# Prologue load placement: small parameter loads moved to the Activation queue, late-use weight and bias loads issued after the first row-RMS step on Pool

A Trainium2 kernel in raw Bass, reviewed for correctness before it was run.

## The reference

~~~python
import numpy as np
import jax
import jax.numpy as jnp
def _softmax(x, axis=-1):
    return jax.nn.softmax(x, axis=axis)
def _gelu(x):
    return jax.nn.gelu(x, approximate=True)
def _silu(x):
    return jax.nn.silu(x)
def _sigmoid(x):
    return jax.nn.sigmoid(x)
def _layernorm(x, axis=-1, eps=1e-05):
    m = jnp.mean(x, axis=axis, keepdims=True)
    v = jnp.var(x, axis=axis, keepdims=True)
    return (x - m) / jnp.sqrt(v + eps)
def _scatter_add(tgt, idx, src, axis=0):
    return tgt.at[idx].add(src)
def _segment_sum(src, seg, n):
    return jax.ops.segment_sum(src, seg, n)
kernel_name = 'mk_cond_resid_d2_seqx_r4_60f772'
def setup_inputs(seed: int=0):
    np.random.seed(seed)
    _w = jnp.asarray
    def _rec_inputs():
        import jax
        import jax.numpy as jnp
        _rk = jax.random.key(seed)
        x = -0.0003929 + 0.9999 * jax.random.normal(jax.random.fold_in(_rk, 1), (4, 512, 512), jnp.float32)
        _lenS = 512 - jax.random.randint(jax.random.fold_in(_rk, 7), (4,), 0, max(1, 512 // 4) + 1, jnp.int32)
        _lenS2 = 512 - jax.random.randint(jax.random.fold_in(_rk, 8), (4,), 0, max(1, 512 // 4) + 1, jnp.int32)
        cond_2048 = 0.00782532 + 1.00527 * jax.random.normal(jax.random.fold_in(_rk, 11), (4, 512), jnp.float32)
        return (x, cond_2048)
    x, cond_2048 = _rec_inputs()
    def _L0_cond_setup():
        import jax, jax.numpy as jnp
        import numpy as np
        HEADS = 16
        EPS = 1e-06
        def _rms_norm(x, g):
            xf = x.astype(jnp.float32)
            y = xf * jax.lax.rsqrt(jnp.mean(xf * xf, axis=-1, keepdims=True) + EPS)
            return y.astype(x.dtype) * g
        key = jax.random.key(seed)
        ks = jax.random.split(key, 6)
        b, n, dim, emb_dim = (4, 512, 512, 512)
        d_head = dim // HEADS
        return {'x': jax.random.normal(ks[0], (b, n, dim), jnp.float32), 'emb': jax.random.normal(ks[1], (b, 1, emb_dim), jnp.float32), 'W_emb': jax.random.normal(ks[2], (emb_dim, 2 * dim), jnp.float32) * emb_dim ** (-0.5), 'b_emb': jnp.zeros((2 * dim,), jnp.float32), 'g_norm': jnp.ones((dim,), jnp.float32), 'W_qkv': jax.random.normal(ks[3], (dim, 3 * dim), jnp.float32) * dim ** (-0.5), 'g_q': jnp.ones((d_head,), jnp.float32), 'g_k': jnp.ones((d_head,), jnp.float32), 'W_out': jax.random.normal(ks[4], (dim, dim), jnp.float32) * dim ** (-0.5)}
    _L0_cond_all = _L0_cond_setup()
    _L0_cond_in = {k: v for k, v in _L0_cond_all.items() if k in ('W_emb', 'b_emb', 'g_norm', 'W_qkv', 'g_q', 'g_k', 'W_out')}
    del _L0_cond_all
    def _L1_cond_setup():
        import jax, jax.numpy as jnp
        import numpy as np
        B, T, D = (16, 128, 512)
        key = jax.random.key(seed)
        k0, k1, k2, k3 = jax.random.split(key, 4)
        scale = 1.0 / np.sqrt(D)
        return {'initial_state': jax.random.normal(k0, (B, D), jnp.float32), 'inputs': jax.random.normal(k1, (B, T, D), jnp.float32), 'W_ih': jax.random.normal(k2, (D, 3 * D), jnp.float32) * scale, 'W_hh': jax.random.normal(k3, (D, 3 * D), jnp.float32) * scale, 'b_ih': jnp.zeros((3 * D,), jnp.float32), 'b_hh': jnp.zeros((3 * D,), jnp.float32)}
    _L1_cond_all = _L1_cond_setup()
    _L1_cond_in = {k: v for k, v in _L1_cond_all.items() if k in ('W_ih', 'W_hh', 'b_ih', 'b_hh')}
    del _L1_cond_all
    return {'x': x, 'cond_2048': cond_2048, 'L0_cond_W_emb': _L0_cond_in['W_emb'], 'L0_cond_b_emb': _L0_cond_in['b_emb'], 'L0_cond_g_norm': _L0_cond_in['g_norm'], 'L0_cond_W_qkv': _L0_cond_in['W_qkv'], 'L0_cond_g_q': _L0_cond_in['g_q'], 'L0_cond_g_k': _L0_cond_in['g_k'], 'L0_cond_W_out': _L0_cond_in['W_out'], 'L1_cond_W_ih': _L1_cond_in['W_ih'], 'L1_cond_W_hh': _L1_cond_in['W_hh'], 'L1_cond_b_ih': _L1_cond_in['b_ih'], 'L1_cond_b_hh': _L1_cond_in['b_hh']}
def reference(x, cond_2048, L0_cond_W_emb, L0_cond_b_emb, L0_cond_g_norm, L0_cond_W_qkv, L0_cond_g_q, L0_cond_g_k, L0_cond_W_out, L1_cond_W_ih, L1_cond_W_hh, L1_cond_b_ih, L1_cond_b_hh):
    import jax
    import jax.numpy as jnp
    def _L0_cond_ref(x, emb, W_emb, b_emb, g_norm, W_qkv, g_q, g_k, W_out):
        import jax, jax.numpy as jnp
        import numpy as np
        HEADS = 16
        EPS = 1e-06
        def _rms_norm(x, g):
            xf = x.astype(jnp.float32)
            y = xf * jax.lax.rsqrt(jnp.mean(xf * xf, axis=-1, keepdims=True) + EPS)
            return y.astype(x.dtype) * g
        b, n, dim = x.shape
        h = HEADS
        d = dim // h
        scale_shift = emb @ W_emb + b_emb
        scale, shift = jnp.split(scale_shift, 2, axis=-1)
        xn = _rms_norm(x, g_norm) * (1.0 + scale) + shift
        qkv = xn @ W_qkv
        qkv = qkv.reshape(b, n, 3, h, d)
        q, k, v = jnp.moveaxis(qkv, 2, 0)
        q = jnp.swapaxes(q, 1, 2)
        k = jnp.swapaxes(k, 1, 2)
        v = jnp.swapaxes(v, 1, 2)
        q = _rms_norm(q, g_q)
        k = _rms_norm(k, g_k)
        logits = jnp.einsum('bhqd,bhkd->bhqk', q, k) * d ** (-0.5)
        attn = jax.nn.softmax(logits, axis=-1)
        o = jnp.einsum('bhqk,bhkd->bhqd', attn, v)
        o = jnp.swapaxes(o, 1, 2).reshape(b, n, dim)
        return o + o @ W_out
    def _L1_cond_ref(initial_state, inputs, W_ih, W_hh, b_ih, b_hh):
        import jax, jax.numpy as jnp
        import numpy as np
        B, T, D = (16, 128, 512)
        def cell(h, x):
            gi = x @ W_ih + b_ih
            gh = h @ W_hh + b_hh
            i_r, i_z, i_n = jnp.split(gi, 3, axis=-1)
            h_r, h_z, h_n = jnp.split(gh, 3, axis=-1)
            r = jax.nn.sigmoid(i_r + h_r)
            z = jax.nn.sigmoid(i_z + h_z)
            n = jnp.tanh(i_n + r * h_n)
            h_new = (1.0 - z) * n + z * h
            return (h_new, h_new)
        xs = jnp.swapaxes(inputs, 0, 1)
        _, hs = jax.lax.scan(cell, initial_state, xs)
        return jnp.swapaxes(hs, 0, 1)
    x = x + _L0_cond_ref(x, cond_2048[:, None, :], L0_cond_W_emb, L0_cond_b_emb, L0_cond_g_norm, L0_cond_W_qkv, L0_cond_g_q, L0_cond_g_k, L0_cond_W_out)
    x = x + _L1_cond_ref(cond_2048, x, L1_cond_W_ih, L1_cond_W_hh, L1_cond_b_ih, L1_cond_b_hh)
    return x
_drawn_inputs = setup_inputs
def setup_inputs(seed=0):
    import zlib
    import numpy as np
    out = dict(_drawn_inputs(seed))
    spreads = {'L0_cond_b_emb': (0.0, 0.1),
     'L0_cond_g_norm': (1.0, 0.2),
     'L0_cond_g_q': (1.0, 0.6),
     'L0_cond_g_k': (1.0, 0.6),
     'L1_cond_b_ih': (0.0, 0.309),
     'L1_cond_b_hh': (0.0, 0.496)}
    factors = {}
    for name, (base, spread) in spreads.items():
        noise = np.random.default_rng([zlib.crc32(name.encode()), seed]).standard_normal(out[name].shape)
        drawn = base * np.exp(spread * noise) if base else spread * noise
        out[name] = jnp.asarray(drawn.astype(out[name].dtype))
    for name, factor in factors.items():
        out[name] = (out[name] * factor).astype(out[name].dtype)
    return out
~~~

## The kernel before

This version passed the check below.

~~~python
from contextlib import ExitStack
import concourse.bass as bass
from concourse import mybir
ALU = mybir.AluOpType
ACT = mybir.ActivationFunctionType
F32 = mybir.dt.float32
AX_X = mybir.AxisListType.X
P = 128
B, T, D = 4, 512, 512
HEADS = 16
DH = D // HEADS
KT = D // P
TT = T // P
G = HEADS // 4
EPS = 1e-6
BLK = P // B
QD = 32
N_TILES = G * TT
N_QUADS = G * TT
LAG = 6
N_SLOTS = N_QUADS + LAG + 1
OUT_STEP = BLK - 1
def attention_gru_kernel(nc, x, cond, W_emb, b_emb, g_norm, W_qkv, g_q, g_k, W_out,
                         W_ih, W_hh, b_ih, b_hh, out):
    with ExitStack() as ctx:
        def sb(name, shape):
            return ctx.enter_context(nc.sbuf_tensor(name, shape, F32))
        def sem(name):
            return ctx.enter_context(nc.semaphore(name))
        wqkv = sb("wqkv", [P, KT, 3 * D])
        wout = sb("wout", [P, KT, D])
        wih = sb("wih", [P, KT, 3 * D])
        whh = sb("whh", [P, KT, 3 * D])
        ident = sb("ident", [P, P])
        gq = sb("gq", [P, 4])
        gk_s = sb("gk_s", [P, 1])
        condT = sb("condT", [P, KT, B])
        bembT = sb("bembT", [P, 2 * KT])
        gnT = sb("gnT", [P, KT])
        mod_all = sb("mod_all", [P, B, 2 * KT])
        mod_b = sb("mod_b", [P, 2 * KT])
        brz = sb("brz", [P, 2 * D])
        binT = sb("binT", [P, KT])
        x1T = sb("x1T", [P, KT, B, T])
        wemb = x1T[:].rearrange("p k b t -> p (k b t)")[:, 0:KT * 2 * D].rearrange("p (k n) -> p k n", k=KT)
        xb = sb("xb", [P, TT, D])
        xr = sb("xr", [P, TT, D])
        xnT = sb("xnT", [P, KT, T])
        xT = sb("xT", [P, KT, T])
        ssq = sb("ssq", [P, TT])
        ms = sb("ms", [P, TT])
        half_neg = sb("half_neg", [P, 8])
        rstd = sb("rstd", [P, TT])
        sq = sb("sq", [P, 2, 2 * P])
        embT = sq[:, 0, :]
        qk_ss = sb("qk_ss", [P, 2, 8])
        qk_ms = sb("qk_ms", [P, 2, 8])
        qk_rs = sb("qk_rs", [P, 2, 8])
        qn = sb("qn", [P, 2, 2 * P])
        qkT = sb("qkT", [P, 2, 2, T])
        q_head = sb("q_head", [P, 2, 4, P])
        v_sb = sb("v_sb", [P, G, TT, P])
        probs = sb("probs", [P, 4, T])
        probsT = sb("probsT", [P, 4, TT, P])
        negmax = sb("negmax", [P, 2, 4])
        sums = sb("sums", [P, 2, 4])
        recip = sb("recip", [P, 4])
        rexp = sb("rexp", [P, P])
        rT_sb = sb("rT_sb", [P, 2, T])
        oT = sb("oT", [P, G, T])
        xr_flat = xr[:].rearrange("p a b -> p (a b)")
        xb_flat = xb[:].rearrange("p a b -> p (a b)")
        gi = xr_flat[:, 0:3 * D]
        brz2 = gi[:, 0:2 * D]
        x1_blk = xb_flat[:, 0:D].rearrange("p (c r) -> p c r", c=KT)
        out_blk = xb_flat[:, D:2 * D].rearrange("p (u r) -> p u r", r=BLK)
        out_full = xb_flat[:, 2 * D:3 * D]
        out_rows = xr_flat[:, 3 * D:4 * D]
        gi_nT = xb_flat[:, 3 * D:4 * D].rearrange("p (t u) -> p t u", t=BLK)
        state = sb("state", [P, 2, KT * B])
        qT = sb("qT", [P, P])
        gate_cols = lambda ap, g, j: ap.rearrange("p (g c j x) -> p g c j x", c=KT, j=4, x=QD)[:, g, :, j, :]
        t_r = sb("t_r", [P, 16])
        t_z = sb("t_z", [P, 16])
        n_new = sb("n_new", [P, 16])
        w_n = sb("w_n", [P, 16])
        n_plus_h = sb("n_plus_h", [P, 16])
        h_minus_n = sb("h_minus_n", [P, 16])
        z_part = sb("z_part", [P, 16])
        wait_mark = sb("wait_mark", [P, 1])
        ps = ctx.enter_context(nc.psum_tensor("ps", [P, 8, 512], F32))
        SC, PO, PJ, PM = (0, 1, 2, 3), 4, (5, 6), 7
        pj = lambda n: SC[n] if n < 4 else PJ[n % 2]
        X_BANKS = (PO, PJ[0], PJ[1], PM)
        RQ, Z, RV, ZT, GR, GZ, GN, PH = range(8)
        rT_ps = ps[:, RV, 0:P]
        v_ps = ps[:, RV, P:P + 16]
        zT_ps = ps[:, ZT, 0:P]
        (ld_cond, ld_emb, ld_wqkv, ld_wout, ld_wih, ld_whh, ld_bias, ld_bias2, ld_x, ld_g, st_out) = (
            sem(n) for n in ("ld_cond", "ld_emb", "ld_wqkv", "ld_wout", "ld_wih", "ld_whh", "ld_bias", "ld_bias2",
                             "ld_x", "ld_g", "st_out"))
        s = {n: sem(n) for n in (
            "ident_zero", "ident_ready", "emb_done", "bemb1", "gn_ready", "pm_zero", "embT_done", "mod_ready", "gk_ready",
            "ssq_done", "rstd_done", "modb_ready", "xr_ready", "xn_ps", "xnT_dve", "xnT_act", "x_ps",
            "xT_ready", "out_sent", "pool_waited",
            "proj_done", "sq_done", "ss_done", "recip_done", "half_ready", "gq_zero", "qhead_ready", "ms_done", "qkms_done", "qkrs_done", "qn_done", "tqk_done", "qkT_ready",
            "s_done", "max_done", "exp_done", "pt_done", "ptev_dve", "ptev_act",
            "rexp_done", "rtr_done", "r_ready", "pv_done", "oT_ready", "ox_ready", "y_done", "x1_ready",
            "brz_ready",  "x1blk_ready", "gi_done", "gi_ready", "gin_ready", "inject_done",
            "outblk_done", "outT_done", "outrow_ready", "outfull_ready",
            "rq_done", "z_done", "rT_done", "qT_done", "zT_done",  "w_done", "v_done",
            "sd_done", "zp_done", "h_ready", "tr_done", "tz_done", "n_done")}
        b4 = lambda ap: ap.rearrange("p (c b) -> p c b", b=B)
        from_block = lambda ap: ap.rearrange("p (c r) -> p c r", r=QD)[:, :, 0:B]
        block = ctx.enter_context(nc.Block())
        @block.sync
        def _(sp):
            nat = lambda w: w.rearrange("(k p) n -> p k n", p=P)
            sp.dma_start(xb[:], x[0].rearrange("(t p) f -> p t f", p=P)).then_inc(ld_x, 16)
            sp.dma_start(wemb, nat(W_emb)).then_inc(ld_emb, 16)
            for k in range(KT):
                sp.dma_start(condT[:, k, :], cond[:, P * k:P * k + P].rearrange("b p -> p b"),
                             allow_slow_non_contiguous=True).then_inc(ld_cond, 16)
            sp.dma_start(bembT[:], b_emb.rearrange("(k p) -> p k", p=P), allow_slow_non_contiguous=True).then_inc(ld_cond, 16)
            sp.dma_start(gnT[:], g_norm.rearrange("(k p) -> p k", p=P), allow_slow_non_contiguous=True).then_inc(ld_cond, 16)
            sp.wait_ge(s["gq_zero"], 1)
            for hh in range(4):
                sp.dma_start(gq[QD * hh:QD * hh + QD, hh:hh + 1], g_q.rearrange("(d o) -> d o", o=1)).then_inc(ld_g, 16)
                sp.dma_start(gk_s[QD * hh:QD * hh + QD, :], g_k.rearrange("(d o) -> d o", o=1)).then_inc(ld_g, 16)
            with sp.Fori(0, B) as b:
                sp.wait_ge(s["xT_ready"], sp.snap(b * KT + KT))
                sp.dma_start(xb[:], x[bass.ds((b + 1) % B, 1), :, :].rearrange("o (t p) f -> p (o t) f", p=P)).then_inc(ld_x, 16)
            sp.wait_ge(s["xr_ready"], (B + 1) * TT)
            sp.dma_start(brz2, b_hh[0:2 * D].partition_broadcast(P)).then_inc(ld_bias2, 16)
            sp.dma_start(gi[:, 2 * D:3 * D], b_hh[2 * D:3 * D].partition_broadcast(P)).then_inc(ld_bias2, 16)
            with sp.Fori(0, T // BLK) as m:
                sp.wait_ge(s["outrow_ready"], sp.snap(m + 3))
                for b in range(B):
                    sp.dma_start(out[b, bass.ds(m * BLK, BLK), :], out_rows[BLK * b:BLK * b + BLK, :]).then_inc(st_out, 16)
                sp.wait_ge(st_out, sp.snap(m * (16 * B) + 16 * B))
                sp.sem_inc(s["out_sent"], 1)
            sp.wait_ge(st_out, 16 * B * T // BLK)
        @block.gpsimd
        def _(pool):
            def await_on_pool(semaphore, value):
                pool.wait_ge(semaphore, value)
                pool.sem_inc(s["pool_waited"], 1)
            nc.gpsimd.memset(gq[:], 0.0).then_inc(s["gq_zero"], 1)
            nc.gpsimd.memset(ident[:], 0.0).then_inc(s["ident_zero"], 1)
            pool.wait_ge(s["ident_zero"], 1)
            nc.gpsimd.affine_select(out=ident[:], in_=ident[:], compare_op=ALU.not_equal, fill=1.0, base=0,
                                    pattern=[[-1, P]], channel_multiplier=1).then_inc(s["ident_ready"], 1)
            nc.gpsimd.memset(half_neg[:], -0.5).then_inc(s["half_ready"], 1)
            pool.dma_start(wqkv[:], W_qkv.rearrange("(k p) n -> p k n", p=P)).then_inc(ld_wqkv, 16)
            pool.dma_start(wout[:], W_out.rearrange("(k p) n -> p k n", p=P)).then_inc(ld_wout, 16)
            pool.dma_start(wih[:], W_ih.rearrange("(k p) n -> p k n", p=P)).then_inc(ld_wih, 16)
            pool.dma_start(whh[:], W_hh.rearrange("(k p) n -> p k n", p=P)).then_inc(ld_whh, 16)
            pool.dma_start(binT[:], b_ih[2 * D:3 * D].rearrange("(k p) -> p k", p=P),
                           allow_slow_non_contiguous=True).then_inc(ld_bias, 16)
            pool.dma_start(brz[:], b_ih[0:2 * D].partition_broadcast(P)).then_inc(ld_bias, 16)
            def separate_heads(b, m):
                if 0 <= m < N_QUADS:
                    g, q = divmod(m, TT)
                    if q == 0:
                        await_on_pool(s["qkT_ready"], pool.snap(b * N_TILES + (TT * g + TT)))
                    if m >= 2:
                        await_on_pool(s["s_done"], pool.snap(b * (4 * N_QUADS) + 4 * (m - 1)))
                    nc.gpsimd.tensor_tensor(q_head[:, m % 2], qkT[:, g % 2, 0, P * q:P * q + P].unsqueeze(1).broadcast_to([P, 4, P]),
                                            gq[:].unsqueeze(2).broadcast_to([P, 4, P]), ALU.mult).then_inc(s["qhead_ready"], 1)
            def rms_of_rows(batch):
                await_on_pool(s["ssq_done"], pool.snap(batch + 1))
                nc.gpsimd.tensor_scalar(ms[:], ssq[:], D * EPS, None, ALU.add).then_inc(s["ms_done"], 1)
                await_on_pool(s["ms_done"], pool.snap(batch + 1))
                nc.gpsimd.tensor_tensor(rstd[:], ms[:], half_neg[:, 0:TT], ALU.pow).then_inc(s["rstd_done"], 1)
            pool.wait_ge(ld_g, 128)
            pool.wait_ge(s["half_ready"], 1)
            rms_of_rows(0)
            with pool.Fori(0, B) as b:
                for n in range(N_TILES):
                    n1 = pool.snap(b * N_TILES + (n + 1))
                    await_on_pool(s["ss_done"], n1)
                    nc.gpsimd.tensor_scalar(qk_ms[:, n % 2], qk_ss[:, n % 2], DH * EPS, None, ALU.add).then_inc(s["qkms_done"], 1)
                    await_on_pool(s["qkms_done"], n1)
                    nc.gpsimd.tensor_tensor(qk_rs[:, n % 2], qk_ms[:, n % 2], half_neg[:], ALU.pow).then_inc(s["qkrs_done"], 1)
                    separate_heads(b, n + 2 - LAG)
                for m in range(N_TILES + 2 - LAG, N_QUADS):
                    separate_heads(b, m)
                rms_of_rows(b + 1)
                await_on_pool(s["oT_ready"], pool.snap(b * G + (G + 1)))
                await_on_pool(s["xT_ready"], pool.snap(b * KT + KT))
                nc.gpsimd.tensor_tensor(xT[:].rearrange("p k t -> p (k t)"), xT[:].rearrange("p k t -> p (k t)"),
                                        oT[:].rearrange("p k t -> p (k t)"), ALU.add).then_inc(s["ox_ready"], 1)
            def copy_x1(first):
                nc.gpsimd.tensor_copy(x1_blk.rearrange("p c (b t) -> p (c b) t", b=B),
                                      x1T[:].rearrange("p c b t -> p (c b) t")[:, :, bass.ds(first, BLK)]
                                      ).then_inc(s["x1blk_ready"], 1)
            await_on_pool(s["x1_ready"], (B + 1) * KT)
            copy_x1(0)
            await_on_pool(s["gi_done"], 1)
            copy_x1(BLK)
            with pool.Fori(0, T // BLK) as m:
                await_on_pool(s["gi_done"], pool.snap(m + 2))
                copy_x1((m + 2) % (T // BLK) * BLK)
                await_on_pool(s["outblk_done"], pool.snap(m * BLK + BLK))
                await_on_pool(s["outT_done"], pool.snap(m + 1))
                nc.gpsimd.tensor_copy(out_full, out_blk.rearrange("p u r -> p (u r)")).then_inc(s["outfull_ready"], 1)
        @block.tensor
        def _(pe):
            def transpose(dst, src):
                return nc.tensor.transpose(dst, src, ident[:])
            pe.wait_ge(ld_cond, 16 * (KT + 2))
            pe.wait_ge(ld_emb, 16)
            pe.wait_ge(s["pm_zero"], 1)
            for k in range(KT):
                for j in range(4):
                    last = nc.tensor.matmul(ps[QD * j:QD * j + B, PM, 0:2 * P], condT[:, k, :],
                                            wemb[:, k, :].rearrange("p (c j x) -> p c j x", c=2 * KT, j=4)[:, :, j, :],
                                            start=(k == 0), stop=(k == KT - 1), tile_position=(0, QD * j))
            last.then_inc(s["emb_done"], 1)
            pe.wait_ge(s["ident_ready"], 1)
            pe.wait_ge(s["mod_ready"], 1)
            with pe.Fori(0, B) as b:
                for c in range(KT):
                    pe.wait_ge(s["x1_ready"], pe.snap(b * KT + (c + 1)))
                    for t in range(TT):
                        if c == 0:
                            pe.wait_ge(s["xr_ready"], pe.snap(b * TT + (t + 1)))
                        last = transpose(ps[:, SC[c], P * t:P * t + P], xr[:, t, P * c:P * c + P])
                    last.then_inc(s["xn_ps"], 1)
                for c in range(KT):
                    for t in range(TT):
                        last = transpose(ps[:, X_BANKS[c], P * t:P * t + P], xb[:, t, P * c:P * c + P])
                    last.then_inc(s["x_ps"], 1)
                pe.wait_ge(ld_wqkv, 16)
                def transpose_qk(i):
                    pe.wait_ge(s["qn_done"], pe.snap(b * N_TILES + (i + 1)))
                    transpose(ps[:, PM, 0:P], qn[:, i % 2, 0:P])
                    transpose(ps[:, PM, P:2 * P], qn[:, i % 2, P:2 * P]).then_inc(s["tqk_done"], 1)
                for slot in range(N_SLOTS):
                    n, i, m = slot, slot - 2, slot - LAG
                    if 0 <= m:
                        if 0 <= m - 2:
                            pe.wait_ge(s["r_ready"], pe.snap(b * N_QUADS + (m - 1)))
                        pe.wait_ge(s["qkT_ready"], pe.snap(b * N_TILES + min(i, N_TILES)))
                    if 0 <= m - 1 < N_QUADS:
                        pe.wait_ge(s["rexp_done"], pe.snap(b * N_QUADS + m))
                        transpose(ps[:, PM, 2 * P:3 * P], rexp[:]).then_inc(s["rtr_done"], 1)
                    if slot >= LAG and i < N_TILES:
                        transpose_qk(i)
                    if 0 <= m < N_QUADS:
                        g, q = divmod(m, TT)
                        pe.wait_ge(s["qhead_ready"], pe.snap(b * N_QUADS + (m + 1)))
                        for hh in range(4):
                            if m == 0:
                                pass
                            elif hh < 2:
                                pe.wait_ge(s["ptev_dve"], pe.snap(b * (2 * N_QUADS) + (2 * m - 1 + hh)))
                            else:
                                pe.wait_ge(s["ptev_act"], pe.snap(b * (2 * N_QUADS) + (2 * m - 3 + hh)))
                            nc.tensor.matmul(ps[:, SC[hh], :], q_head[:, m % 2, hh, :], qkT[:, g % 2, 1, :],
                                             start=True, stop=True).then_inc(s["s_done"], 1)
                    if 0 <= m - 1 < N_QUADS:
                        g, q = divmod(m - 1, TT)
                        if q == 0:
                            pe.wait_ge(s["oT_ready"], pe.snap(b * G + (g + 1)))
                        pe.wait_ge(s["ptev_dve"], pe.snap(b * (2 * N_QUADS) + 2 * m))
                        pe.wait_ge(s["ptev_act"], pe.snap(b * (2 * N_QUADS) + 2 * m))
                        for kc in range(TT):
                            for hh in range(4):
                                last = nc.tensor.matmul(
                                    ps[QD * hh:QD * hh + QD, PO, P * q:P * q + P],
                                    v_sb[:, g, kc, QD * hh:QD * hh + QD], probsT[:, hh, kc, :],
                                    start=(kc == 0), stop=(kc == TT - 1), tile_position=(0, QD * hh))
                        last.then_inc(s["pv_done"], 1)
                    if 0 <= m < N_QUADS:
                        for hh in range(4):
                            pe.wait_ge(s["exp_done"], pe.snap(b * (4 * N_QUADS) + (4 * m + hh + 1)))
                            for kc in range(TT):
                                last = transpose(ps[:, SC[hh], P * kc:P * kc + P], probs[:, hh, P * kc:P * kc + P])
                            last.then_inc(s["pt_done"], 1)
                    if n < N_TILES:
                        if n == 0:
                            pe.wait_ge(s["xnT_dve"], pe.snap(b * 2 + 2))
                            pe.wait_ge(s["xnT_act"], pe.snap(b * 2 + 2))
                        if n >= 4:
                            if n >= 6:
                                pe.wait_ge(s["qn_done"], pe.snap(b * N_TILES + (n - 1)))
                            else:
                                pe.wait_ge(s["xT_ready"], pe.snap(b * KT + KT))
                        for k in range(KT):
                            g, t = divmod(n, TT)
                            last = nc.tensor.matmul(ps[:, pj(n), 0:3 * P], xnT[:, k, P * t:P * t + P],
                                                    wqkv[:, k, :].rearrange("p (a g n) -> p a g n", a=3, g=G)[:, :, g, :],
                                                    start=(k == 0), stop=(k == KT - 1))
                        last.then_inc(s["proj_done"], 1)
                    if slot < LAG and 0 <= i:
                        if i == 0:
                            pe.wait_ge(s["xT_ready"], pe.snap(b * KT + KT))
                        else:
                            pe.wait_ge(s["qkT_ready"], pe.snap(b * N_TILES + i))
                        transpose_qk(i)
                pe.wait_ge(ld_wout, 16)
                pe.wait_ge(s["oT_ready"], pe.snap(b * G + (G + 1)))
                for c in range(KT):
                    for k in range(KT):
                        last = nc.tensor.matmul(ps[:, SC[c], :], wout[:, k, P * c:P * c + P], oT[:, k, :],
                                                start=(k == 0), stop=(k == KT - 1))
                    last.then_inc(s["y_done"], 1)
            pe.wait_ge(ld_wih, 16)
            pe.wait_ge(ld_whh, 16)
            GI_PIECES = [(gate, c, k) for gate in range(3) for c in range(KT) for k in range(KT)]
            def gi_pieces(pieces):
                for gate, c, k in pieces:
                    cols = slice(D * gate + P * c, D * gate + P * c + P)
                    lhsT, rhs = (wih[:, k, cols], x1_blk[:, k, :]) if gate == 2 else (x1_blk[:, k, :], wih[:, k, cols])
                    last = nc.tensor.matmul(ps[:, (GR, GZ, GN)[gate], P * c:P * c + P], lhsT, rhs,
                                            start=(k == 0), stop=(k == KT - 1))
                return last
            def pieces_of(u):
                return GI_PIECES[len(GI_PIECES) * u // (BLK - 1):len(GI_PIECES) * (u + 1) // (BLK - 1)]
            def inject(bank, width, gates, u):
                for j in range(4):
                    last = nc.tensor.matmul(ps[QD * j:QD * j + B, bank, 0:width], ident[:, u::BLK], gate_cols(gi, gates, j),
                                            start=True, stop=False, tile_position=(0, QD * j))
                return last
            def add_hidden_side(bank, width, gates, prev):
                for k in range(KT):
                    for j in range(4):
                        last = nc.tensor.matmul(ps[QD * j:QD * j + B, bank, 0:width], prev[:, B * k:B * k + B],
                                                gate_cols(whh[:, k, :], gates, j), start=False, stop=(k == KT - 1),
                                                tile_position=(0, QD * j))
                return last
            R_AND_N, Z_ONLY = slice(0, 3, 2), 1
            def output_rows():
                for c in range(KT):
                    last = transpose(ps[:, PH, P * c:P * c + P], out_full[:, P * c:P * c + P])
                return last
            pe.wait_ge(s["x1blk_ready"], 1)
            gi_pieces(GI_PIECES).then_inc(s["gi_done"], 1)
            pe.wait_ge(s["gi_ready"], 1)
            pe.wait_ge(ld_bias2, 16 * 2)
            pe.wait_ge(s["qT_done"], 1)
            inject(RQ, 2 * P, R_AND_N, 0)
            pe.wait_ge(s["zT_done"], 1)
            inject(Z, P, Z_ONLY, 0).then_inc(s["inject_done"], 1)
            with pe.Fori(0, T // BLK) as m:
                for u in range(BLK):
                    t1 = pe.snap(m * BLK + (u + 1))
                    t2 = pe.snap(m * BLK + (u + 2))
                    pe.wait_ge(s["h_ready"], t1)
                    add_hidden_side(RQ, 2 * P, R_AND_N, state[:, (u - 1) % 2, :]).then_inc(s["rq_done"], 1)
                    add_hidden_side(Z, P, Z_ONLY, state[:, (u - 1) % 2, :]).then_inc(s["z_done"], 1)
                    if u == BLK - 1:
                        pe.wait_ge(s["gi_ready"], pe.snap(m + 2))
                    pe.wait_ge(s["qT_done"], t2)
                    inject(RQ, 2 * P, R_AND_N, (u + 1) % BLK)
                    if u == 0:
                        pe.wait_ge(s["x1blk_ready"], pe.snap(m + 2))
                        pe.wait_ge(s["gin_ready"], pe.snap(m + 1))
                    if u < BLK - 1:
                        last = gi_pieces(pieces_of(u))
                    if u == BLK - 2:
                        last.then_inc(s["gi_done"], 1)
                    pe.wait_ge(s["zT_done"], t2)
                    inject(Z, P, Z_ONLY, (u + 1) % BLK).then_inc(s["inject_done"], 1)
                    if u == OUT_STEP:
                        pe.wait_ge(s["outfull_ready"], pe.snap(m + 1))
                        pe.wait_ge(s["outrow_ready"], pe.snap(m + 1))
                        output_rows().then_inc(s["outT_done"], 1)
            pe.wait_ge(s["outfull_ready"], T // BLK + 1)
            pe.wait_ge(s["outrow_ready"], T // BLK + 1)
            output_rows().then_inc(s["outT_done"], 1)
        @block.scalar
        def _(act):
            def sum_squares():
                for t in range(TT):
                    last = nc.scalar.activation(xr[:, t, :], xb[:, t, :], ACT.Square, accum_out=ssq[:, t:t + 1])
                last.then_inc(s["ssq_done"], 1)
            act.wait_ge(ld_x, 16)
            sum_squares()
            act.wait_ge(ld_g, 128)
            nc.scalar.mul(gk_s[:], gk_s[:], DH ** 0.5).then_inc(s["gk_ready"], 1)
            with act.Fori(0, B) as b:
                act.wait_ge(s["modb_ready"], act.snap(b + 1))
                for c in (1, 3):
                    act.wait_ge(s["xn_ps"], act.snap(b * KT + (c + 1)))
                    nc.scalar.activation(xnT[:, c, :], ps[:, SC[c], :], ACT.Identity, bias=mod_b[:, KT + c:KT + c + 1],
                                         scale=mod_b[:, c:c + 1]).then_inc(s["xnT_act"], 1)
                for c in range(KT):
                    act.wait_ge(s["x_ps"], act.snap(b * KT + (c + 1)))
                    if c == 0:
                        act.wait_ge(s["x1_ready"], act.snap(b * KT + KT))
                    nc.scalar.activation(xT[:, c, :], ps[:, X_BANKS[c], :], ACT.Copy).then_inc(s["xT_ready"], 1)
                act.wait_ge(s["gk_ready"], 1)
                for slot in range(N_SLOTS):
                    j, i, m = slot - 1, slot - 2, slot - LAG
                    if 0 <= j < N_TILES:
                        g, t = divmod(j, TT)
                        act.wait_ge(s["proj_done"], act.snap(b * N_TILES + (j + 1)))
                        nc.scalar.activation(v_sb[:, g, t, :], ps[:, pj(j), 2 * P:3 * P], ACT.Copy)
                        nc.scalar.activation(sq[:, j % 2, :], ps[:, pj(j), 0:2 * P], ACT.Square).then_inc(s["sq_done"], 1)
                    if 0 <= i < N_TILES:
                        act.wait_ge(s["tqk_done"], act.snap(b * N_TILES + (i + 1)))
                    if 0 <= m - 1 < N_QUADS:
                        g, q = divmod(m - 1, TT)
                        act.wait_ge(s["rtr_done"], act.snap(b * N_QUADS + m))
                        nc.scalar.activation(rT_sb[:, g % 2, P * q:P * q + P], ps[:, PM, 2 * P:3 * P], ACT.Copy).then_inc(s["r_ready"], 1)
                    if 0 <= i < N_TILES:
                        g, t = divmod(i, TT)
                        nc.scalar.activation(qkT[:, g % 2, 0, P * t:P * t + P], ps[:, PM, 0:P], ACT.Copy)
                        nc.scalar.activation(qkT[:, g % 2, 1, P * t:P * t + P], ps[:, PM, P:2 * P], ACT.Copy,
                                             scale=gk_s[:]).then_inc(s["qkT_ready"], 1)
                    if 0 <= m < N_QUADS:
                        for hh in range(4):
                            act.wait_ge(s["max_done"], act.snap(b * (4 * N_QUADS) + (4 * m + hh + 1)))
                            nc.scalar.activation(probs[:, hh, :], ps[:, SC[hh], :], ACT.Exp,
                                                 bias=negmax[:, m % 2, hh:hh + 1],
                                                 accum_out=sums[:, m % 2, hh:hh + 1]).then_inc(s["exp_done"], 1)
                        for hh in (2, 3):
                            act.wait_ge(s["pt_done"], act.snap(b * (4 * N_QUADS) + (4 * m + hh + 1)))
                            nc.scalar.activation(probsT[:, hh, :, :].rearrange("p k q -> p (k q)"), ps[:, SC[hh], :],
                                                 ACT.Copy).then_inc(s["ptev_act"], 1)
                act.wait_ge(ld_x, act.snap(b * 16 + 32))
                sum_squares()
            act.wait_ge(ld_bias, 16 * 2)
            def evacuate_gi_n():
                for c in range(KT):
                    last = nc.scalar.activation(gi_nT[:, :, B * c:B * c + B].rearrange("p t b -> p b t"),
                                                ps[:, GN, P * c:P * c + P].rearrange("p (b t) -> p b t", b=B),
                                                ACT.Identity, bias=binT[:, c:c + 1])
                return last
            def evacuate_rows():
                return nc.scalar.activation(out_rows, ps[:, PH, :], ACT.Copy)
            act.wait_ge(s["gi_done"], 1)
            evacuate_gi_n().then_inc(s["gin_ready"], 1)
            with act.Fori(0, T // BLK) as m:
                for u in range(BLK):
                    t1 = act.snap(m * BLK + (u + 1))
                    t2 = act.snap(m * BLK + (u + 2))
                    act.wait_ge(s["rT_done"], t1)
                    nc.scalar.activation(b4(t_r[:]), from_block(rT_ps), ACT.Tanh, scale=0.5).then_inc(s["tr_done"], 1)
                    act.wait_ge(s["v_done"], t1)
                    nc.scalar.activation(n_new[:], v_ps, ACT.Tanh).then_inc(s["n_done"], 1)
                    act.wait_ge(s["zT_done"], t2)
                    nc.scalar.activation(b4(t_z[:]), from_block(zT_ps), ACT.Tanh, scale=0.5).then_inc(s["tz_done"], 1)
                act.wait_ge(s["gi_done"], act.snap(m + 2))
                evacuate_gi_n().then_inc(s["gin_ready"], 1)
                act.wait_ge(s["outT_done"], act.snap(m + 1))
                act.wait_ge(s["out_sent"], act.snap(m + 1))
                evacuate_rows().then_inc(s["outrow_ready"], 1)
            act.wait_ge(s["outT_done"], T // BLK + 1)
            act.wait_ge(s["out_sent"], T // BLK + 1)
            evacuate_rows().then_inc(s["outrow_ready"], 1)
        @block.vector
        def _(dve):
            prime = (("x1_ready", KT), ("oT_ready", 1), ("outrow_ready", 1), ("out_sent", 2))
            for name, count in prime:
                dve.sem_inc(s[name], count)
            def over_rms(batch):
                dve.wait_ge(s["rstd_done"], dve.snap(batch + 1))
                for t in range(TT):
                    nc.vector.tensor_scalar(xr[:, t, :], xb[:, t, :], rstd[:, t:t + 1], None, ALU.mult).then_inc(s["xr_ready"], 1)
            nc.vector.memset(ps[:, PM, :], 0.0).then_inc(s["pm_zero"], 1)
            dve.wait_ge(ld_cond, 16 * (KT + 2))
            nc.vector.tensor_scalar_add(bembT[:, 0:KT], bembT[:, 0:KT], 1.0).then_inc(s["bemb1"], 1)
            nc.vector.tensor_scalar_mul(gnT[:], gnT[:], D ** 0.5).then_inc(s["gn_ready"], 1)
            over_rms(0)
            dve.wait_ge(s["emb_done"], 1)
            nc.vector.transpose(embT, ps[:, PM, 0:2 * P]).then_inc(s["embT_done"], 1)
            dve.wait_ge(s["embT_done"], 1)
            dve.wait_ge(s["bemb1"], 1)
            dve.wait_ge(s["gn_ready"], 1)
            for c in range(KT):
                nc.vector.tensor_scalar(mod_all[:, :, c], embT[:, QD * c:QD * c + B], bembT[:, c:c + 1], gnT[:, c:c + 1],
                                        ALU.add, ALU.mult)
                last = nc.vector.tensor_scalar(mod_all[:, :, KT + c], embT[:, QD * (KT + c):QD * (KT + c) + B],
                                               bembT[:, KT + c:KT + c + 1], None, ALU.add)
            last.then_inc(s["mod_ready"], 1)
            dve.wait_ge(s["mod_ready"], 1)
            with dve.Fori(0, B) as b:
                nc.vector.tensor_copy(mod_b[:].rearrange("p (o n) -> p o n", o=1),
                                      mod_all[:, bass.ds(b, 1), :]).then_inc(s["modb_ready"], 1)
                dve.wait_ge(s["modb_ready"], dve.snap(b + 1))
                for c in (0, 2):
                    dve.wait_ge(s["xn_ps"], dve.snap(b * KT + (c + 1)))
                    nc.vector.tensor_scalar(xnT[:, c, :], ps[:, SC[c], :], mod_b[:, c:c + 1], mod_b[:, KT + c:KT + c + 1],
                                            ALU.mult, ALU.add).then_inc(s["xnT_dve"], 1)
                def over_qk_rms(j):
                    dve.wait_ge(s["qkrs_done"], dve.snap(b * N_TILES + (j + 1)))
                    nc.vector.tensor_tensor(
                        qn[:, j % 2, :].rearrange("p (h d) -> p h d", d=DH),
                        ps[:, pj(j), 0:2 * P].rearrange("p (h d) -> p h d", d=DH),
                        qk_rs[:, j % 2, :].unsqueeze(2).broadcast_to([P, 8, DH]), ALU.mult).then_inc(s["qn_done"], 1)
                for slot in range(N_SLOTS):
                    j, m = slot - 1, slot - LAG
                    if 0 <= j < N_TILES:
                        dve.wait_ge(s["sq_done"], dve.snap(b * N_TILES + (j + 1)))
                        nc.vector.reduce_sum(qk_ss[:, j % 2, :], sq[:, j % 2, :].rearrange("p (h d) -> p h d", d=DH),
                                             AX_X).then_inc(s["ss_done"], 1)
                    if 2 <= slot <= LAG:
                        over_qk_rms(j - 1)
                    if 0 <= m < N_QUADS:
                        for hh in range(4):
                            dve.wait_ge(s["s_done"], dve.snap(b * (4 * N_QUADS) + (4 * m + hh + 1)))
                            nc.vector.reduce_max(negmax[:, m % 2, hh:hh + 1], ps[:, SC[hh], :], AX_X,
                                                 negate=True).then_inc(s["max_done"], 1)
                        for hh in (0, 1):
                            dve.wait_ge(s["pt_done"], dve.snap(b * (4 * N_QUADS) + (4 * m + hh + 1)))
                            nc.vector.tensor_copy(probsT[:, hh, :, :].rearrange("p k q -> p (k q)"),
                                                  ps[:, SC[hh], :]).then_inc(s["ptev_dve"], 1)
                        dve.wait_ge(s["exp_done"], dve.snap(b * (4 * N_QUADS) + (4 * m + 4)))
                        nc.vector.reciprocal(recip[:], sums[:, m % 2, :]).then_inc(s["recip_done"], 1)
                    if LAG <= slot and j < N_TILES:
                        over_qk_rms(j)
                    if 0 <= m < N_QUADS:
                        dve.wait_ge(s["recip_done"], dve.snap(b * N_QUADS + (m + 1)))
                        if m > 0:
                            dve.wait_ge(s["rtr_done"], dve.snap(b * N_QUADS + m))
                        nc.vector.tensor_copy(rexp[:].rearrange("p (h d) -> p h d", d=DH),
                                              recip[:].unsqueeze(2).broadcast_to([P, 4, DH])).then_inc(s["rexp_done"], 1)
                    if 0 <= m - 1 < N_QUADS and (m - 1) % TT == TT - 1:
                        dve.wait_ge(s["pv_done"], dve.snap(b * N_QUADS + m))
                        dve.wait_ge(s["r_ready"], dve.snap(b * N_QUADS + m))
                        nc.vector.tensor_tensor(oT[:, (m - 1) // TT, :], ps[:, PO, :], rT_sb[:, (m - 1) // TT % 2, :], ALU.mult).then_inc(s["oT_ready"], 1)
                over_rms(b + 1)
                dve.wait_ge(s["ox_ready"], dve.snap(b + 1))
                for c in range(KT):
                    dve.wait_ge(s["y_done"], dve.snap(b * KT + (c + 1)))
                    nc.vector.tensor_tensor(x1T[:, c, bass.ds(b, 1), :], ps[:, SC[c]:SC[c] + 1, :], xT[:, c:c + 1, :],
                                            ALU.add).then_inc(s["x1_ready"], 1)
            dve.wait_ge(s["x1_ready"], (B + 1) * KT)
            dve.wait_ge(ld_bias, 16 * 2)
            dve.wait_ge(ld_bias2, 16 * 2)
            nc.vector.tensor_tensor(brz[:], brz[:], brz2, ALU.add).then_inc(s["brz_ready"], 1)
            nc.vector.memset(ps[:, RQ, :], 0.0).then_inc(s["qT_done"], 1)
            nc.vector.memset(out_full, 0.0).then_inc(s["outfull_ready"], 1)
            nc.vector.memset(ps[:, Z, :], 0.0).then_inc(s["zT_done"], 1)
            nc.vector.tensor_copy(state[:, 1, :], condT[:].rearrange("p k b -> p (k b)")).then_inc(s["h_ready"], 1)
            dve.wait_ge(s["brz_ready"], 1)
            def evacuate_gi_rz():
                nc.vector.tensor_tensor(gi[:, 0:D], ps[:, GR, :], brz[:, 0:D], ALU.add)
                return nc.vector.tensor_tensor(gi[:, D:2 * D], ps[:, GZ, :], brz[:, D:2 * D], ALU.add)
            dve.wait_ge(s["gi_done"], 1)
            evacuate_gi_rz().then_inc(s["gi_ready"], 1)
            dve.wait_ge(s["h_ready"], 1)
            with dve.Fori(0, T // BLK) as m:
                for u in range(BLK):
                    t1 = dve.snap(m * BLK + (u + 1))
                    t2 = dve.snap(m * BLK + (u + 2))
                    prev, new = state[:, (u - 1) % 2, :], state[:, u % 2, :]
                    if u == BLK - 1:
                        dve.wait_ge(s["inject_done"], t1)
                        dve.wait_ge(s["gi_done"], dve.snap(m + 2))
                        evacuate_gi_rz().then_inc(s["gi_ready"], 1)
                    dve.wait_ge(s["rq_done"], t1)
                    nc.vector.transpose(rT_ps, ps[:, RQ, 0:P]).then_inc(s["rT_done"], 1)
                    nc.vector.transpose(qT[:], ps[:, RQ, P:2 * P]).then_inc(s["qT_done"], 1)
                    if u == 0:
                        dve.wait_ge(s["gin_ready"], dve.snap(m + 1))
                    dve.wait_ge(s["tr_done"], t1)
                    dve.wait_ge(s["qT_done"], t2)
                    nc.vector.scalar_tensor_tensor(out=b4(w_n[:]), in0=b4(t_r[:]), scalar=1.0, in1=from_block(qT[:]),
                                                   op0=ALU.add, op1=ALU.mult).then_inc(s["w_done"], 1)
                    dve.wait_ge(s["w_done"], t1)
                    nc.vector.scalar_tensor_tensor(out=v_ps, in0=w_n[:], scalar=0.5, in1=gi_nT[:, u, :],
                                                   op0=ALU.mult, op1=ALU.add).then_inc(s["v_done"], 1)
                    dve.wait_ge(s["z_done"], t1)
                    nc.vector.transpose(zT_ps, ps[:, Z, 0:P]).then_inc(s["zT_done"], 1)
                    dve.wait_ge(s["n_done"], t1)
                    nc.vector.tensor_tensor(h_minus_n[:], prev, n_new[:], ALU.subtract)
                    nc.vector.tensor_tensor(n_plus_h[:], n_new[:], prev, ALU.add).then_inc(s["sd_done"], 1)
                    dve.wait_ge(s["sd_done"], t1)
                    nc.vector.memset(wait_mark[:], 0.0)
                    dve.wait_ge(s["tz_done"], t1)
                    nc.vector.scalar_tensor_tensor(out=z_part[:], in0=h_minus_n[:], scalar=0.5, in1=t_z[:],
                                                   op0=ALU.mult, op1=ALU.mult).then_inc(s["zp_done"], 1)
                    dve.wait_ge(s["zp_done"], t1)
                    nc.vector.scalar_tensor_tensor(out=new, in0=n_plus_h[:], scalar=0.5, in1=z_part[:],
                                                   op0=ALU.mult, op1=ALU.add).then_inc(s["h_ready"], 1)
                    dve.wait_ge(s["h_ready"], t2)
                    if u == 0:
                        dve.wait_ge(s["outfull_ready"], dve.snap(m + 1))
                    nc.vector.tensor_tensor(out_blk[:, :, u:u + 1], new.unsqueeze(2),
                                            x1T[:].rearrange("p c b t -> p (c b) t")[:, :, bass.ds(m * BLK + u, 1)],
                                            ALU.add).then_inc(s["outblk_done"], 1)
_INS = ["x", "cond_2048", "L0_cond_W_emb", "L0_cond_b_emb", "L0_cond_g_norm", "L0_cond_W_qkv", "L0_cond_g_q",
        "L0_cond_g_k", "L0_cond_W_out", "L1_cond_W_ih", "L1_cond_W_hh", "L1_cond_b_ih", "L1_cond_b_hh"]
def kernel(**inputs):
    import numpy as _np
    import concourse.bacc as _bacc
    from concourse import mybir as _mybir
    from concourse.bass_utils import run_bass_kernel_spmd as _run
    nc = _bacc.Bacc("TRN2", target_bir_lowering=False, num_devices=1)
    arrays, args = {}, []
    for name in _INS:
        a = _np.ascontiguousarray(inputs[name])
        arrays[f"in_{name}"] = a
        args.append(nc.dram_tensor(f"in_{name}", a.shape, _mybir.dt.from_np(a.dtype), kind="ExternalInput").ap())
    args.append(nc.dram_tensor("out_0", (B, T, D), F32, kind="ExternalOutput").ap())
    attention_gru_kernel(nc, *args)
    r = _run(nc, [arrays], core_ids=[0])
    return r.results[0]["out_0"]
~~~

## The change

The change shortens the start of the kernel. The many small strided loads (`condT`, `bembT`, `gnT`, `gq`, `gk_s`) move from the SP queue to the Activation queue, so SP issues only the first `xb` load and `wemb` before its batch loop. On Pool only `wqkv` is loaded up front. The loads of `wout`, `wih`, `whh`, `binT` and `brz` are issued after `rms_of_rows(0)`, and the `ld_g` wait moves down to just before the batch loop, so the first reciprocal-RMS is not held behind data it does not need.

~~~diff
--- before.py
+++ after.py
@@ -117,17 +117,8 @@
         def _(sp):
             nat = lambda w: w.rearrange("(k p) n -> p k n", p=P)
             sp.dma_start(xb[:], x[0].rearrange("(t p) f -> p t f", p=P)).then_inc(ld_x, 16)
             sp.dma_start(wemb, nat(W_emb)).then_inc(ld_emb, 16)
-            for k in range(KT):
-                sp.dma_start(condT[:, k, :], cond[:, P * k:P * k + P].rearrange("b p -> p b"),
-                             allow_slow_non_contiguous=True).then_inc(ld_cond, 16)
-            sp.dma_start(bembT[:], b_emb.rearrange("(k p) -> p k", p=P), allow_slow_non_contiguous=True).then_inc(ld_cond, 16)
-            sp.dma_start(gnT[:], g_norm.rearrange("(k p) -> p k", p=P), allow_slow_non_contiguous=True).then_inc(ld_cond, 16)
-            sp.wait_ge(s["gq_zero"], 1)
-            for hh in range(4):
-                sp.dma_start(gq[QD * hh:QD * hh + QD, hh:hh + 1], g_q.rearrange("(d o) -> d o", o=1)).then_inc(ld_g, 16)
-                sp.dma_start(gk_s[QD * hh:QD * hh + QD, :], g_k.rearrange("(d o) -> d o", o=1)).then_inc(ld_g, 16)
             with sp.Fori(0, B) as b:
                 sp.wait_ge(s["xT_ready"], sp.snap(b * KT + KT))
                 sp.dma_start(xb[:], x[bass.ds((b + 1) % B, 1), :, :].rearrange("o (t p) f -> p (o t) f", p=P)).then_inc(ld_x, 16)
             sp.wait_ge(s["xr_ready"], (B + 1) * TT)
@@ -151,14 +142,8 @@
             nc.gpsimd.affine_select(out=ident[:], in_=ident[:], compare_op=ALU.not_equal, fill=1.0, base=0,
                                     pattern=[[-1, P]], channel_multiplier=1).then_inc(s["ident_ready"], 1)
             nc.gpsimd.memset(half_neg[:], -0.5).then_inc(s["half_ready"], 1)
             pool.dma_start(wqkv[:], W_qkv.rearrange("(k p) n -> p k n", p=P)).then_inc(ld_wqkv, 16)
-            pool.dma_start(wout[:], W_out.rearrange("(k p) n -> p k n", p=P)).then_inc(ld_wout, 16)
-            pool.dma_start(wih[:], W_ih.rearrange("(k p) n -> p k n", p=P)).then_inc(ld_wih, 16)
-            pool.dma_start(whh[:], W_hh.rearrange("(k p) n -> p k n", p=P)).then_inc(ld_whh, 16)
-            pool.dma_start(binT[:], b_ih[2 * D:3 * D].rearrange("(k p) -> p k", p=P),
-                           allow_slow_non_contiguous=True).then_inc(ld_bias, 16)
-            pool.dma_start(brz[:], b_ih[0:2 * D].partition_broadcast(P)).then_inc(ld_bias, 16)
             def separate_heads(b, m):
                 if 0 <= m < N_QUADS:
                     g, q = divmod(m, TT)
                     if q == 0:
@@ -171,11 +156,17 @@
                 await_on_pool(s["ssq_done"], pool.snap(batch + 1))
                 nc.gpsimd.tensor_scalar(ms[:], ssq[:], D * EPS, None, ALU.add).then_inc(s["ms_done"], 1)
                 await_on_pool(s["ms_done"], pool.snap(batch + 1))
                 nc.gpsimd.tensor_tensor(rstd[:], ms[:], half_neg[:, 0:TT], ALU.pow).then_inc(s["rstd_done"], 1)
-            pool.wait_ge(ld_g, 128)
             pool.wait_ge(s["half_ready"], 1)
             rms_of_rows(0)
+            pool.dma_start(wout[:], W_out.rearrange("(k p) n -> p k n", p=P)).then_inc(ld_wout, 16)
+            pool.dma_start(wih[:], W_ih.rearrange("(k p) n -> p k n", p=P)).then_inc(ld_wih, 16)
+            pool.dma_start(whh[:], W_hh.rearrange("(k p) n -> p k n", p=P)).then_inc(ld_whh, 16)
+            pool.dma_start(binT[:], b_ih[2 * D:3 * D].rearrange("(k p) -> p k", p=P),
+                           allow_slow_non_contiguous=True).then_inc(ld_bias, 16)
+            pool.dma_start(brz[:], b_ih[0:2 * D].partition_broadcast(P)).then_inc(ld_bias, 16)
+            pool.wait_ge(ld_g, 128)
             with pool.Fori(0, B) as b:
                 for n in range(N_TILES):
                     n1 = pool.snap(b * N_TILES + (n + 1))
                     await_on_pool(s["ss_done"], n1)
@@ -371,8 +362,17 @@
             pe.wait_ge(s["outrow_ready"], T // BLK + 1)
             output_rows().then_inc(s["outT_done"], 1)
         @block.scalar
         def _(act):
+            for k in range(KT):
+                act.dma_start(condT[:, k, :], cond[:, P * k:P * k + P].rearrange("b p -> p b"),
+                             allow_slow_non_contiguous=True).then_inc(ld_cond, 16)
+            act.dma_start(bembT[:], b_emb.rearrange("(k p) -> p k", p=P), allow_slow_non_contiguous=True).then_inc(ld_cond, 16)
+            act.dma_start(gnT[:], g_norm.rearrange("(k p) -> p k", p=P), allow_slow_non_contiguous=True).then_inc(ld_cond, 16)
+            act.wait_ge(s["gq_zero"], 1)
+            for hh in range(4):
+                act.dma_start(gq[QD * hh:QD * hh + QD, hh:hh + 1], g_q.rearrange("(d o) -> d o", o=1)).then_inc(ld_g, 16)
+                act.dma_start(gk_s[QD * hh:QD * hh + QD, :], g_k.rearrange("(d o) -> d o", o=1)).then_inc(ld_g, 16)
             def sum_squares():
                 for t in range(TT):
                     last = nc.scalar.activation(xr[:, t, :], xb[:, t, :], ACT.Square, accum_out=ssq[:, t:t + 1])
                 last.then_inc(s["ssq_done"], 1)
~~~

## The check

The check is the build for the chip, then a run in the instruction-level simulator with its race detector on. The run must end, and the outputs must be finite and agree with the reference within bounds. The ways it can end:

A. it passes
B. a data race: two accesses to the same memory (SBUF, PSUM or DRAM) that nothing orders, a PSUM bank conflict among them
C. a semaphore race: a wait that different increments can meet, or an increment or clear that is not ordered with a wait and can change what the wait sees
D. deadlock or hang: instructions wait on each other for ever, whether the build finds the cycle, the simulator stops, or the run times out
E. NaN or inf turns up in an output or on the way
F. wrong values: finite, but they differ from the reference by more than the check allows
G. a read of memory that was never written or still holds another tile's data, or an access out of bounds
H. the build refuses the kernel: no space, an operand or instruction that the hardware rules do not allow, or a check of the builder such as low-precision accumulation
I. the chip stops the program with an error

## The review, before the run

The arithmetic, shapes, access patterns and PSUM use are untouched. The risk lies in orderings that the old issue positions supplied and in new waiting cycles.

**`gq` (least trusted place).** Three parties touch it.
- Pool zeroes it with `nc.gpsimd.memset(gq[:], 0.0).then_inc(s["gq_zero"], 1)`.
- The Activation queue then loads four disjoint [32, 1] pieces after `act.wait_ge(s["gq_zero"], 1)`. The wait precedes all eight `ld_g` loads in the same stream, as it did on SP.
- Pool reads it only in `separate_heads`, inside the batch loop. The moved `pool.wait_ge(ld_g, 128)` still stands before `with pool.Fori(0, B)`.
- `rms_of_rows(0)` now runs ahead of that wait. It touches only `ssq`, `ms`, `rstd` and `half_neg`, which are covered by `ssq_done`, `ms_done` and `half_ready`.

**`gk_s`.** The loads are on the Activation queue, but issue order does not mean arrival. `act.wait_ge(ld_g, 128)` still precedes `nc.scalar.mul(gk_s[:], ...)`, and later reads follow `act.wait_ge(s["gk_ready"], 1)`.

**Transitive edges lost.**
- DVE used to learn of `ld_g` through `rstd_done`. DVE never touches `gq` or `gk_s`, so nothing depended on that.
- SP used to be ordered after `gq_zero`. Its remaining transfers move `xb`, `wemb`, the `b_hh` pieces and the output, none of which involve `gq`.

**Counts.**
- `ld_cond`: KT + 2 = 6 loads × 16 = 96. PE and DVE both wait for `16 * (KT + 2)`, the full total, so no partial sum can satisfy the wait.
- `ld_g`: 8 × 16 = 128. Activation and Pool wait for exactly that.
- `ld_bias`: 2 × 16 = 32. Activation and DVE wait for 32.
- `ld_wqkv`, `ld_wout`, `ld_wih`, `ld_whh`: one load each, and PE waits for 16 before first use.
- `ld_x`: unchanged. The second load follows `xT_ready` ≥ 4, which Activation reaches only after its wait for 16.

**Deadlock.**
- Activation waits for `gq_zero`, which comes from Pool's first instruction, with nothing before it.
- Activation then waits for `ld_x`, which SP issues first and unconditionally.
- Pool waits for `ssq_done` from `sum_squares`, which needs only `ld_x` and the passed `gq_zero`.
- Pool issues the late loads and waits for `ld_g`, whose loads Activation issued before `sum_squares`. No edge goes back to Pool.
- PE needs `ld_cond`, `ld_emb` and `pm_zero` for the embedding. Later it needs `ld_wout` and `ld_wih`, both issued before Pool enters its loop. No Pool load waits on PE.

**Deferred destinations.** `wout`, `wih`, `whh`, `binT` and `brz` are separate allocations, not views of a reused buffer. Writing them later cannot hit live data. DVE updates `brz` only after `dve.wait_ge(ld_bias, 16 * 2)`.

**Reused views.**
- `wemb` lies in `x1T`. It is still loaded from SP, PE reads it after `ld_emb`, and DVE passes `emb_done` before any `x1T` write.
- `condT` is read last in the `state` copy, and DVE passed `ld_cond` at the start.
- `embT` lies in `sq`. Activation writes `sq` only after `modb_ready`, behind DVE's `mod_ready`.

**Queue legality.** The Trainium skill's DMA page puts plain transfers from SP and Activation on the same hardware-generated path. These are fp32 copies with no cast or accumulate. The worst strided one has 128 × 4 = 512 elements, far below the 65,535-descriptor limit per engine.

**Build and scope.** The moved lines use names from the enclosing function. A wait directly before a `Fori` already occurs on PE and DVE in the passing version.

**Numerics and PSUM.** No operation or bank assignment changed. `PM` stays ordered by `pm_zero`, `emb_done` and `mod_ready`.

Chances: A 94%, B 2%, C 1%, D 1%, E 0.3%, F 0.4%, G 0.5%, H 0.6%, I 0.2%.

Forecast: A.

## The result

The version passed the check.

## Which parts matter

Each of these was run through the same check:

- the change without its part at lines 121 to 129 (from `for k in range(KT):`) of the kernel before: failed with a data race ("RaceCondition: Single-core race (core 0) / WRITE(condT) without proper synchronization with prior op WRITE(condT) that updates ld_cond to 16, but this WRITE only waited on ld_cond >= 0. Both are SDMA packets (numbered per (queue, engine) ring, over the whole run, in the order their producers registered them): prior is packets on HWDGE queue of Activation (qActDynamicHW) engines 0,1,2,3,4,5,6,7,8,9,10,11,12,13,14,15 (#0 on engine 0); current is packets on HWDGE queue of SP (qSPDynamicHW) engines 0,1,2,3,4,5,6,7,8,9,10,11,12,13,14,15 (#2 on engine 0): diff")
- the change without its part at lines 175 to 178 (from `pool.wait_ge(ld_g, 128)`) of the kernel before: deadlocked ("DeadlockException: Deadlock detected! / simulate(): machine quiescent with 5 timeline(s) still parked — deadlock: /   core 0 I-145: parked on SemWait { wait: SyncWait { sync_type: semaphore, id: 133, ant_name: Some("ss_done"), wait_mode: sem_ge_reg, wait_value: None, wait_reg: Some("Pool_tmp_142") }, receive_overhead_ns: 8 }")
- the change without its part at lines 375 to 375 (from `def sum_squares():`) of the kernel before: deadlocked ("DeadlockException: Deadlock detected! / simulate(): machine quiescent with 13 timeline(s) still parked — deadlock: /   core 0 I-141: parked on SemWait { wait: SyncWait { sync_type: semaphore, id: 109, ant_name: Some("ld_g"), wait_mode: sem_ge_imm, wait_value: Some(128), wait_reg: None }, receive_overhead_ns: 8 }")

## Why

The change only moves loads and the waits on `gq_zero` and `ld_g`. What must survive is that each load exists exactly once, that its destination is free when it lands, that its issuing engine reaches the issue without needing the data, and that every reader still waits for the full count.

**Each load once.** `condT`, `bembT`, `gnT`, `gq` and `gk_s` left SP and appear at the head of Activation. The full totals are 6 × 16 = 96 for `ld_cond` and 8 × 16 = 128 for `ld_g`, which is what the waits ask for. Two runs decide this.
- With the SP copies kept as well, the detector reported `WRITE(condT)` from SP against `WRITE(condT)` from Activation, with `ld_cond` waited only at 0. `ld_cond` would have gained 192, so a wait for 96 could also have been met by a mixture of both sets.
- With the Activation copies left out, nothing raises `ld_g` or `ld_cond`. The run deadlocked on `ld_g` at 128. Both Activation and Pool wait for that value, and the quoted message does not name the engine.

**Late weights on Pool.** `wout`, `wih`, `whh`, `binT` and `brz` are now issued after `rms_of_rows(0)` and before `with pool.Fori(0, B) as b:`. With that part left out, the earlier copies were still gone and no load raised `ld_wout`. The run deadlocked, with one wait on `ss_done` through a Pool register.

In code order, PE's `pe.wait_ge(ld_wout, 16)` stands after the slot loop of trip b = 0. Pool's first `await_on_pool(s["ss_done"], n1)` of trip b = 1 needs 17. By the code, PE can finish trip 0's 16 tiles and park on `ld_wout`. DVE then parks on `y_done`, and Pool goes through its trip 0 into trip 1 and parks there. The message does not print the count or trip, so this is a reading of the code.

The same reading says that a `wout` load placed after Pool's batch loop would hang: Pool could not leave the loop without PE, and PE could not leave trip 0 without that load (not run). The other late loads are first waited for after the batch loops, so this argument does not cover them.

**No cycle at the start.** Pool's `ssq_done` wait needs Activation's `sum_squares`. Before it, Activation waits only for `gq_zero`, raised by Pool's first instruction, and `ld_x`, raised by SP's first load. Activation issues the `ld_g` loads before `sum_squares`, so neither engine's `ld_g` wait precedes its supply.

**`gq` and `gk_s`.** The zeroing and the loads are ordered by `act.wait_ge(s["gq_zero"], 1)`. Dropping it would leave Pool's memset unordered with four writes to `gq` (not run). Pool's reads are ordered by `pool.wait_ge(ld_g, 128)`. They are also ordered through `qkT_ready`, because Activation passes its own `ld_g` wait before its batch loop. For `gk_s`, `act.wait_ge(ld_g, 128)` precedes the in-place `nc.scalar.mul`, so the issuing engine does not rely on issue order.

**Free destinations.** The late targets are allocations of their own, and DVE changes `brz` only after `dve.wait_ge(ld_bias, 16 * 2)`.

The evidence does not settle whether the prologue became shorter. It also does not show whether each single moved wait is necessary, since the runs left out whole parts.

## On a chip

The Trainium skill's DMA page says that loads issued from SP, Activation and Pool share the same 16 DMA engines and that two loads in flight are ordered only by a full semaphore count; by the code, the waits on the moved loads ask for full totals. Whether the start is faster on a chip, with 14 small loads now issued by Activation before its first squares, is left open; nothing shown measures it.

## The review in hindsight

The forecast of A was right. The deciding step was the deadlock walk, above all "Later it needs `ld_wout` and `ld_wih`, both issued before Pool enters its loop", together with the count of loads per semaphore. The three runs with parts left out fail on exactly those points: a duplicated load, a missing `ld_wout`, a missing `ld_g`.

One small flaw did not affect the result. "The worst strided one has 128 × 4 = 512 elements" overlooks `bembT`, which is [128, 8], or 1024 elements, still far under the limit. The review's account of `gq` was right. It credited Pool's own `ld_g` wait for the reads; `qkT_ready`, which Activation raises after its own `ld_g` wait, orders them too.

## What to carry to other kernels

When loads move between engine queues, match every removed issue with one added issue and recount the semaphore: keeping the old copies gave a write-write race here, and both runs with copies missing deadlocked. When loads move later on an engine, check that their issue point comes before any wait of that engine that depends on a consumer of the data. A deadlock message may name a wait some way from the missing load, as `ss_done` did here, so follow the chain back to a semaphore that nobody raises or to a cycle of waits.
